# A change to a kernel

A Trainium2 kernel in raw Bass. Each change is traced through the code before it is run; then its result is given, and at the end why.

## The inputs

From the reference program:

~~~python
kernel_name = 'mk_flamingo_gated_d4_seqx_r8_8ae23c'
~~~

The reference program's inputs, by name, type and shape:

~~~text
x: float32 [128, 64, 128]
ctx_1024: float32 [128, 64, 128]
mask_BxS_ik0: int32 [128, 64]
mask_Bx1xSxS2_ik1: int32 [128, 1, 64, 64]
mask_BxS2_ik1: int32 [128, 64]
g_xattn: float32 [4]
g_ffn: float32 [4]
L0_xattn_igate_w: float32 [8, 384]
L0_xattn_igate_b: float32 [8]
L0_xattn_fgate_w: float32 [8, 384]
L0_xattn_fgate_b: float32 [8]
L0_xattn_norm_w: float32 [128]
L0_ffn_w1_w: float32 [512, 128]
L0_ffn_w1_s: float32 [512]
L0_ffn_w2_w: float32 [512, 128]
L0_ffn_w2_s: float32 [512]
L0_ffn_h1_w: float32 [512, 512]
L0_ffn_h1_s: float32 [512]
L0_ffn_h2_w: float32 [512, 512]
L0_ffn_h2_s: float32 [512]
L0_ffn_w3_w: float32 [128, 512]
L0_ffn_w3_s: float32 [128]
L1_xattn_wq: float32 [128, 128]
L1_xattn_bq: float32 [128]
L1_xattn_wk: float32 [128, 128]
L1_xattn_bk: float32 [128]
L1_xattn_wv: float32 [128, 128]
L1_xattn_bv: float32 [128]
L1_xattn_wo: float32 [128, 128]
L1_xattn_bo: float32 [128]
L1_ffn_w_gate: float32 [384, 128]
L1_ffn_w_up: float32 [384, 128]
L1_ffn_w_down: float32 [128, 384]
L2_xattn_W_out: float32 [128, 128]
L2_xattn_b_out: float32 [128]
L2_ffn_Wg: float32 [8, 128, 128]
L2_ffn_Wu: float32 [8, 128, 128]
L2_ffn_Wd: float32 [8, 128, 128]
L2_ffn_Wr: float32 [128, 8]
L2_ffn_temperature: float32 [1]
L3_xattn_Wq_w: float32 [128, 128]
L3_xattn_Wq_b: float32 [128]
L3_xattn_Wk_w: float32 [128, 128]
L3_xattn_Wk_b: float32 [128]
L3_ffn_wqkv: float32 [2, 128, 1536]
L3_ffn_q_scale: float32 [2, 64]
L3_ffn_k_scale: float32 [2, 64]
L3_ffn_wo: float32 [2, 512, 128]
L3_ffn_ln_g: float32 [2, 128]
L3_ffn_ln_b: float32 [2, 128]
L3_ffn_w1: float32 [2, 128, 682]
L3_ffn_b1: float32 [2, 682]
L3_ffn_w2: float32 [2, 341, 128]
L3_ffn_b2: float32 [2, 128]
~~~

## The kernel

This version passes the check below. Parts that the changes do not touch are left out, as marked.

~~~python
from contextlib import ExitStack
import numpy as np
import concourse.bass as bass
from concourse import mybir
F32 = mybir.dt.float32
BF16 = mybir.dt.bfloat16
I32 = mybir.dt.int32
I16 = mybir.dt.int16
ALU = mybir.AluOpType
ACT = mybir.ActivationFunctionType
AX = mybir.AxisListType.X
P = 128
S = 64
NB = 128
NT = NB * S // P
PAIRS = NT // 2
CH = 512
# ... lines 18 to 24 left out
class Stage:
# ... lines 26 to 34 left out
    def sb(self, name, shape, dt=F32):
        return self.stack.enter_context(self.nc.sbuf_tensor(f"{self.name}_{name}", list(shape), dt))
    def two(self, name, shape, dt=F32):
        return [self.sb(f"{name}{j}", shape, dt) for j in range(2)]
    def sem(self, name):
        self.sems.append(self.nc.alloc_semaphore(f"{self.name}_{name}"))
        return self.sems[-1]
    def counter(self, name, start=1):
        sem = self.sem(name)
# ... lines 44 to 47 left out
def at(it, j, lag, work, pairs=PAIRS):
# ... lines 49 to 51 left out
def steps(eng, step, pairs=PAIRS):
    for it in (-1, 0):
# ... lines 54 to 58 left out
    for it in (pairs - 1, pairs):
# ... lines 60 to 62 left out
BEFORE = 4
def done(it, j, back=0):
    return it * 4 + j + 1 + BEFORE - back
def ahead(it, j, more):
    later = done(it, j, -more)
    return min(later, NT + BEFORE) if isinstance(it, int) else later
def at4(it, j, lag, work, quads=QUADS):
    quad, j = it + (j + lag) // 4, (j + lag) % 4
    if not isinstance(quad, int) or 0 <= quad < quads:
        work(quad, j)
def steps4(eng, step, quads=QUADS):
    for it in (-1, 0):
# ... lines 75 to 79 left out
    for it in (quads - 1, quads):
        for j in range(4):
            step(it, j)
def setup(nc, m, d):
    LOADS = 4
    part = NT // LOADS
    with Stage(nc, "setup") as st:
        loaded, filled = st.sem("loaded"), st.sem("filled")
        x_in = [st.sem(f"x_in{n}") for n in range(LOADS)]
# ... lines 89 to 116 left out
def norm_header(nc, m, name, s6=None):
    s6 = m.S6 if s6 is None else s6
    with Stage(nc, name) as st:
        delta, spread = st.sb("delta", [P, NT]), st.sb("spread", [P, NT])
        step, rooted = st.sem("step"), st.sem("rooted")
# ... lines 122 to 148 left out
def repeat_heads(ap, h):
    return ap[:, None, :].broadcast_to([ap.shape[0], h, ap.shape[1]])
def gated_memory(nc, m, d):
    H, W = 8, 16
    KW = H * S
    with Stage(nc, "gates") as st:
        wq, wk, wv = st.sb("wq", [P, 2 * H]), st.sb("wk", [P, 2 * H]), st.sb("wv", [P, 2 * H])
        bias, weights = st.sb("bias", [P, 2 * H]), st.sem("weights")
        xn, xnT, ctxT = (st.two(n, [P, TPC, P]) for n in ("xn", "xnT", "ctxT"))
        ctx_in, normed_x, turned, copied = (st.sem2(n) for n in ("ctx_in", "normed_x", "turned", "copied"))
        summed, biased = st.sem2("summed"), st.sem2("biased")
        joined = st.sem("joined")
        bank = [m.A[j][:, 0:CH].rearrange("p (t k) -> p t k", t=TPC) for j in range(2)]
        sums = [m.B[j][:, 0:TPC * 2 * H].rearrange("p (t h) -> p t h", t=TPC) for j in range(2)]
        with nc.Block() as block:
            @block.sync
# ... lines 165 to 170 stand in the diff
                        sp.dma_start(ctxT[j][:], d["ctxT"][bass.ds(it * 8 + 4 * j, TPC)].rearrange("t p k -> p t k"))\
                          .then_inc(ctx_in[j], 16)
            @block.vector
            def _(dve):
                def norm_x(it, j):
                    dve.wait_ge(turned[j], past(it))
                    normed_chunk(dve, m, xn[j], it * 8 + 4 * j).then_inc(normed_x[j], 1)
# ... lines 178 to 183 left out
                def step(it, j):
                    at(it, j, 1, norm_x, CHUNK_PAIRS)
                    at(it, j, -2, add_bias, CHUNK_PAIRS)
# ... lines 187 to 205 left out
                def step(it, j):
                    at(it, j, 0, turn_x, CHUNK_PAIRS)
                    at(it, j, -1, gates, CHUNK_PAIRS)
# ... lines 209 to 215 left out
                def step(it, j):
                    at(it, j, 0, copy_x, CHUNK_PAIRS)
                steps(act, step, CHUNK_PAIRS)
    with Stage(nc, "decay") as st:
        f0, l0 = st.sb("f0", [P, NT, H]), st.sb("l0", [P, NT, H])
        step, logged, cum = st.sem("step"), st.sem("logged"), st.sem("cum")
        forget = m.gate[:, :, H:2 * H]
        flat = lambda x: x[:].rearrange("p t h -> p (t h)")
        with nc.Block() as block:
# ... lines 225 to 230 stand in the diff
                sums = m.A[0][:, 0:NT * H].rearrange("p (t h) -> p t h", t=NT)
                dve.tensor_copy(m.fsum[:], sums)
# ... lines 233 to 243 left out
    with Stage(nc, "memory") as st:
        xn, qT, ctxT = st.two("xn", [P, P]), st.two("qT", [P, P]), st.two("ctxT", [P, P])
# ... lines 246 to 248 left out
        vd = st.two("vd", [P, 2, H // 2, 2, W + 1])
# ... lines 250 to 255 left out
        ctx_in, ctx2_in, normed_x, turned, copied = (e[n] for n in ("ctx_in", "ctx2_in", "normed_x", "turned", "copied"))
        ones_set = st.sem("ones_set")
# ... lines 258 to 300 left out
                    dve.tensor_reduce(top[j][:], z, AX, ALU.max).then_inc(e["max_done"][j], 1)
# ... lines 302 to 327 left out
                def step(it, j):
                    at(it, j, -1, weigh)
                    at(it, j, 2, norm_x)
                    at(it, j, -2, outputs)
                    at(it, j, 0, shift)
# ... lines 333 to 349 left out
                def step(it, j):
                    at(it, j, -1, copy_c)
                    at(it, j, 1, copy_x)
                    at(it, j, 0, exps)
# ... lines 354 to 392 left out
                def step(it, j):
                    at(it, j, 0, decays)
                    at(it, j, 0, scores)
                    at(it, j, -1, turn_c)
                    at(it, j, 1, turn_x)
                    at(it, j, -1, mix)
# ... lines 399 to 403 left out
        loaded, scaled = st.sem("loaded"), st.sem("scaled")
# ... lines 405 to 429 left out
                    dve.tensor_scalar(var[j][:], var[j][:], 1.0 / W, 1e-5, ALU.mult, ALU.add).then_inc(n["spread"][j], 1)
# ... lines 431 to 436 left out
                    dve.tensor_tensor(xs, xs, out[j][:], ALU.add).then_inc(n["added"][j], 1)
# ... lines 438 to 442 left out
                def step(it, j):
                    at(it, j, 0, variance, CHUNK_PAIRS)
                    at(it, j, 1, center, CHUNK_PAIRS)
                    at(it, j, 0, invert, CHUNK_PAIRS)
                    at(it, j, -2, update, CHUNK_PAIRS)
# ... lines 448 to 457 left out
                def step(it, j):
                    at(it, j, 0, root, CHUNK_PAIRS)
                    at(it, j, 1, square, CHUNK_PAIRS)
# ... lines 461 to 475 left out
        last = normed(dve, m, dst[:, t], first + t)
# ... lines 477 to 481 left out
        normed_x, turned, copied, placed = (st.sem2(n) for n in ("normed_x", "turned", "copied", "placed"))
        routed, kept = st.sem2("routed"), st.sem2("kept")
        bank = [m.A[j][:, 0:CH].rearrange("p (t k) -> p t k", t=TPC) for j in range(2)]
# ... lines 485 to 501 left out
                def step(it, j):
                    at(it, j, 1, norm_x, CHUNK_PAIRS)
                    if router:
                        at(it, j, -2, keep, CHUNK_PAIRS)
# ... lines 506 to 520 left out
                def step(it, j):
                    at(it, j, 0, turn, CHUNK_PAIRS)
                    if router:
                        at(it, j, -1, route, CHUNK_PAIRS)
# ... lines 525 to 535 left out
                def step(it, j):
                    at(it, j, 0, copy_x, CHUNK_PAIRS)
# ... lines 538 to 550 left out
        last = dve.bn_stats(m.S6[:, first + k, :], m.X[:, first + k, :])
    return last
def l0_ffn(nc, m, d, own):
    F = 4
    xnT = own.enter_context(nc.sbuf_tensor("l0f_xnT", [P, NT, P], F32))
    sb = lambda n, shape: own.enter_context(nc.sbuf_tensor(f"l0f_{n}", shape, F32))
# ... lines 557 to 568 left out
        down, scaled_y, added = st.sem2("down"), st.sem2("scaled_y"), st.sem2("added")
# ... lines 570 to 632 left out
def l2_ffn(nc, m, d, own):
    E = 8
    LOWER, UPPER, CENTER = 0.5 - float(np.log(4.0 / 3.0)), 0.5, 1.0 / float(np.e)
    xnT = own.enter_context(nc.sbuf_tensor("l2f_xnT", [P, NT, P], F32))
    wr = own.enter_context(nc.sbuf_tensor("l2f_wr", [P, E], F32))
    mix = own.enter_context(nc.sbuf_tensor("l2f_mix", [P, NT, E], F32))
# ... lines 639 to 641 left out
        loaded = st.sem("loaded")
# ... lines 643 to 656 left out
        step, exped = st.sem("step"), st.sem("exped")
# ... lines 658 to 706 left out
    with Stage(nc, "l2f") as st:
        gate, hid = st.two("gate", [P, 2, CH]), st.two("hid", [P, 2, CH])
        up, silued, hidden, down = (st.sem2(n) for n in ("up", "silued", "hidden", "down"))
        added = [st.counter(f"added{j}", TPC + 1) for j in range(2)]
        def used(experts):
            return (experts + 1) * TPC + 1
        bank = lambda j, e, n: (m.A, m.B)[e % 2][j][:, n * CH:n * CH + CH]
        with nc.Block() as block:
# ... lines 715 to 739 left out
                def step(it, e):
                    if exists(it):
                        expand(it, e, 0)
                    if exists(before(it, e)[0]):
                        contract(*before(it, e), 1)
                    if exists(it):
                        expand(it, e, 1)
                        contract(it, e, 0)
# ... lines 748 to 756 left out
            def _(dve):
# ... lines 758 to 769 left out
                def measure(it, j):
# ... lines 771 to 774 left out
                def step(it, e):
                    if exists(it):
                        multiply(it, e, 0)
                    if exists(before(it, e)[0]):
                        add(*before(it, e), 1)
                        if e == 0:
                            measure(it - 1, 1)
                    if exists(it):
                        multiply(it, e, 1)
                        add(it, e, 0)
                        if e == E - 1:
                            measure(it, 0)
                each_expert(dve, step)
def attention16(nc, m, d, name, projected, gate_at):
    H, W = 16, 8
    E, R = 4, 4
# ... lines 791 to 803 stand in the diff
                      ((wq, "wq"), (wk, "wk"), (wv, "wv"), (bq, "bq"), (bk, "bk"))]
            loads += [(bv[:], d[f"{name}_bv"][0:1, :].rearrange("o c -> c o"))]
# ... lines 806 to 815 stand in the diff
        vd = [st.sb(f"vd{j}", [P, 2, G, 2, W + 1]) for j in range(4)]
# ... lines 817 to 828 stand in the diff
        s = s_banks[:, :, 0:E * S]
        s_heads = s.rearrange("p r (e k) -> p r e k", e=E)
# ... lines 831 to 841 stand in the diff
                for tile, src in loads:
# ... lines 843 to 849 stand in the diff
                        for u in range(2):
                            sp.dma_start(ctx2[j][u * S:u * S + S], d["ctx"][:, bass.ds(t * 2, 2), :])\
                              .then_inc(ctx2_in[j], 16)
                def step(it, j):
                    at4(it, j, 4, load_ctx)
                steps4(sp, step)
            @block.gpsimd
            def _(pool):
# ... lines 858 to 860 left out
                def spread_k(it, j):
# ... lines 862 to 867 left out
                    pool.tensor_tensor(kx[j % 2][:], k[:, :, None, :].broadcast_to([P, 2, E, S]),
                                       head_of_4[:, None, :, None].broadcast_to([P, 2, E, S]), ALU.mult)\
                        .then_inc(spread, 1)
                def apart(it, j):
                    pool.wait_ge(ctx2_in[j], it * 32 + 32)
                    pool.wait_ge(mixed, done(it, j, 4))
                    by_pair = lambda x: x.rearrange("p b (g u w) -> p (b g) u w", g=G, u=2)
                    pool.tensor_tensor(vd[j][:, :, :, :, 0:W].rearrange("p b g u w -> p (b g) u w"),
# ... lines 876 to 886 stand in the diff
                def norm_x(it, j):
                    dve.wait_ge(turned, done(it, j, 2))
                    normed(dve, m, xn[j % 2][:], it * 4 + j).then_inc(normed_x, 1)
                def shift(it, j):
                    dve.wait_ge(scored, done(it, j))
                    dve.tensor_reduce(top[j % 2][:], s_heads, AX, ALU.max).then_inc(max_done, 1)
                    dve.wait_ge(max_done, done(it, j))
                    dve.wait_ge(p_turned, done(it, j, 2))
                    dve.tensor_tensor(prob[j % 2][:].rearrange("p (r e) k -> p r e k", r=R), s_heads,
                                      top[j % 2][:, :, :, None].broadcast_to([P, R, E, S]), ALU.subtract)\
                       .then_inc(shifted, 1)
                def outputs(it, j):
                    dve.wait_ge(mixed, done(it, j))
                    dve.reciprocal(inv[j % 2][:], out[:, :, W]).then_inc(inverted, 1)
                    dve.wait_ge(inverted, done(it, j))
                    dve.wait_ge(o_turned, done(it, j, 2))
                    dve.tensor_tensor(per_head(o[j % 2][:], H, W), out[:, :, 0:W], spread_heads(inv[j % 2][:], W),
                                      ALU.mult).then_inc(o_done, 1)
# ... lines 905 to 910 stand in the diff
                    t = it * 4 + j
# ... lines 912 to 919 stand in the diff
                    for b in range(2):
# ... lines 921 to 939 stand in the diff
            def _(act):
# ... lines 941 to 947 stand in the diff
                    act.wait_ge(p_turned, done(it, j))
# ... lines 949 to 964 stand in the diff
                    act.activation(prob[j % 2][:], prob[j % 2][:], ACT.Exp, scale=by).then_inc(exped, 1)
                def set_q(it, j):
# ... lines 967 to 972 stand in the diff
                act.wait_ge(loaded, 16 * len(loads))
# ... lines 974 to 980 stand in the diff
                    if projected:
                        at4(it, j, 2, copy_x)
                        at4(it, j, 2, set_k)
                        at4(it, j, 2, keep_v)
                    at4(it, j, 0, exps)
                    if projected:
                        at4(it, j, 2, set_q)
                steps4(act, step)
            @block.tensor
# ... lines 990 to 1000 stand in the diff
                    for r in range(R):
                        for b in range(2):
                            rows_of, c = slice(r * 32, r * 32 + 32), slice(b * S, b * S + S)
                            last = pe.matmul(s[c, r], qT[j % 2][rows_of, c], kx[j % 2][rows_of, b],
                                             start=projected, stop=True)
                    last.then_inc(scored, 1)
                def turn_o(it, j):
# ... lines 1008 to 1014 stand in the diff
                    pe.wait_ge(p_copied, done(it, j, 1))
                    p = prob[j % 2][:].rearrange("p h k -> p (h k)")
                    for g in range(G):
                        last = pe.transpose(turned_p[:, g * P:g * P + P], p[:, g * P:g * P + P], m.ident[:])
                    last.then_inc(p_turned, 1)
# ... lines 1020 to 1035 stand in the diff
                    pe.matmul(x_in, wq[:], xnT[j % 2][:], start=True, stop=True).then_inc(q_made, 1)
                def mix(it, j):
                    pe.wait_ge(values, done(it, j))
                    pe.wait_ge(o_copied if projected else o_done, done(it, j, 1))
                    pe.wait_ge(p_copied, done(it, j))
                    for g in range(G):
                        for b in range(2):
                            last = pe.matmul(mixes[b * S:b * S + S, g * NW:(g + 1) * NW],
                                             pT[j % 2][:, g, b * S:b * S + S],
                                             vd[j][:, b, g].rearrange("p u w -> p (u w)"), start=True, stop=True)
# ... lines 1046 to 1077 stand in the diff
def l2_xattn(nc, m, d, own):
    attention16(nc, m, d, "l2x", False, 2)
def l3_xattn(nc, m, d, own):
    with Stage(nc, "l3x") as st:
        wq, wk, bq, bk = st.sb("wq", [P, P]), st.sb("wk", [P, P]), st.sb("bq", [P, 1]), st.sb("bk", [P, 1])
        raw = st.sb("raw", [P, NT, S], I32)
        factor, extra = st.sb("factor", [P, NT, S]), st.sb("extra", [P, NT, S])
        loads = [(wq, "l3x_wq"), (wk, "l3x_wk"), (bq, "l3x_bq"), (bk, "l3x_bk"), (raw, "l3x_mask")]
        xn, xnT, qT, kT = (st.two(n, [P, P]) for n in ("xn", "xnT", "qT", "kT"))
        ctxT = st.sb("ctxT", [P, NT, P])
# ... lines 1088 to 1091 left out
        loaded, masked, zeroed = st.sem("loaded"), st.sem("masked"), st.sem("zeroed")
# ... lines 1093 to 1095 left out
            st.sem2(n) for n in ("ctx_in", "normed_x", "turned", "copied", "proj", "q_set", "scored",
                                 "times", "plus", "max_done", "exped", "p_turned", "p_copied", "mixed",
                                 "inverted", "gated", "added"))
# ... lines 1099 to 1107 left out
                                 d["ctxT"][bass.ds(part * tiles, tiles)].rearrange("t p k -> p t k"))\
# ... lines 1109 to 1148 left out
                def step(it, j):
                    at(it, j, 2, norm_x)
                    at(it, j, -2, update)
                    at(it, j, -1, invert)
                    at(it, j, 0, weigh)
                    at(it, j, -2, measure)
# ... lines 1155 to 1181 left out
                def step(it, j):
                    at(it, j, 1, set_qk)
                    at(it, j, -1, copy_p)
                    at(it, j, 2, copy_x)
                    at(it, j, 0, exps)
# ... lines 1187 to 1214 left out
                def step(it, j):
                    at(it, j, 1, project)
                    at(it, j, 0, scores)
                    at(it, j, -1, turn_p)
                    at(it, j, 2, turn_x)
                    at(it, j, -1, mix)
# ... lines 1221 to 1223 left out
        own, all_ = st.sb("own", [P, 1]), st.sb("all", [P, 1])
        own_max, all_max, step = st.sem("own_max"), st.sem("all_max"), st.sem("step")
# ... lines 1226 to 1241 left out
    sb = lambda n, s, dt=F32: own.enter_context(nc.sbuf_tensor("l1f_" + n, s, dt))
# ... lines 1243 to 1254 left out
        loaded, step, turned, ready = st.sem("loaded"), st.sem("step"), st.sem("turned"), st.sem("ready")
# ... lines 1256 to 1305 left out
        normed_x, rounded, quantized, turned, copied = (
            st.sem2(n) for n in ("normed_x", "rounded", "quantized", "turned", "copied"))
        bank = [m.A[j][:, 0:CH].rearrange("p (t k) -> p t k", t=TPC) for j in range(2)]
# ... lines 1309 to 1317 left out
                def step(it, j):
                    at(it, j, 1, norm_x, CHUNK_PAIRS)
                    at(it, j, 0, quantize, CHUNK_PAIRS)
# ... lines 1321 to 1329 left out
                def step(it, j):
                    at(it, j, 0, turn, CHUNK_PAIRS)
# ... lines 1332 to 1341 left out
                def step(it, j):
                    at(it, j, 1, scale_and_round, CHUNK_PAIRS)
                    at(it, j, 0, copy_x, CHUNK_PAIRS)
                steps(act, step, CHUNK_PAIRS)
    with Stage(nc, "l1f_ugmax") as st:
        made, seen = st.sem2("made"), st.sem2("seen")
# ... lines 1348 to 1368 left out
    def done(c, o):
        return c * F + o + 1 + F
# ... lines 1371 to 1388 left out
        made, up_rounded, gate_rounded, up_kept, gate_kept, siged, rounded, clipped, seen = (
            st.counter(n, F) for n in ("made", "up_rounded", "gate_rounded", "up_kept", "gate_kept", "siged", "rounded",
                                    "clipped", "seen"))
        times, spread = [st.counter(f"times{o}") for o in range(F)], st.counter("spread")
# ... lines 1393 to 1415 left out
                def step(c, o):
                    lagging(c, 0, round_both, o)
                    lagging(c, -1, sigmoid, o)
# ... lines 1419 to 1440 left out
                def step(c, o):
                    lagging(c, 0, keep, o, gate_rounded, gr, gateq, gate_kept)
                    lagging(c, -1, round_sigmoid, o)
                    lagging(c, 0, keep, o, up_rounded, ur, upq, up_kept)
                    lagging(c, -1, clip_sigmoid, o)
                    lagging(c, -2, find, o)
                    lagging(c, -1, multiply_sigmoid, o)
# ... lines 1448 to 1460 left out
            step = st.sem("step")
# ... lines 1462 to 1476 left out
        siged, rounded, clipped, h_rounded, kept, product, seen = (
            st.counter(n, F) for n in ("siged", "rounded", "clipped", "h_rounded", "kept", "product", "seen"))
        times, spread = [st.counter(f"times{o}") for o in range(F)], st.counter("spread")
# ... lines 1480 to 1491 left out
                def step(c, o):
                    lagging(c, 0, sigmoid, o)
                    lagging(c, -1, round_h, o)
# ... lines 1495 to 1520 left out
                def step(c, o):
                    lagging(c, 0, round_sigmoid, o)
                    lagging(c, -2, find, o)
                    lagging(c, 0, clip_sigmoid, o)
                    lagging(c, -1, multiply, o)
                    lagging(c, 0, multiply_sigmoid, o)
# ... lines 1527 to 1541 left out
        multiplied, rounded, quantized, down, added = (
            st.sem2(n) for n in ("multiplied", "rounded", "quantized", "down", "added"))
# ... lines 1544 to 1563 left out
                def step(it, j):
                    at(it, j, 1, multiply, CHUNK_PAIRS)
                    at(it, j, 0, quantize, CHUNK_PAIRS)
                    at(it, j, -1, update, CHUNK_PAIRS)
# ... lines 1568 to 1576 left out
                def step(it, j):
                    at(it, j, 1, scale_and_round, CHUNK_PAIRS)
# ... lines 1579 to 1589 left out
                def step(it, j):
                    at(it, j, 0, contract, CHUNK_PAIRS)
                steps(pe, step, CHUNK_PAIRS)
HEADS3, W3 = 8, 64
INNER = HEADS3 * W3
HID3 = int(P * 4 * 2 / 3)
PARTS3 = [(n, min(P, HID3 - n)) for n in range(0, HID3, P)]
def local_attention(nc, m, d, y, layer):
    G = HEADS3 // 2
    with Stage(nc, f"la{layer}") as st:
        wq, wk, wv = (st.sb(n, [P, INNER]) for n in ("wq", "wk", "wv"))
        wo = st.sb("wo", [P, G, P])
        cos, sin = st.sb("cos", [P, 2, W3]), st.sb("sin", [P, 2, W3])
        by, by_swapped = st.sb("by", [P, 2, W3]), st.sb("by_swapped", [P, 2, W3])
        loads = [(wq, d["l3f_wq"][layer]), (wk, d["l3f_wk"][layer]), (wv, d["l3f_wv"][layer]),
# ... lines 1605 to 1607 left out
        sq, scaled, turned, sines = (st.two(n, [P, 2, INNER]) for n in ("sq", "scaled", "turned", "sines"))
        length, rlen = st.two("length", [P, 2 * HEADS3]), st.two("rlen", [P, 2 * HEADS3])
        error = st.two("error", [P, 2 * HEADS3])
        qkT = st.two("qkT", [P, 2, G, P])
        vd = [st.sb(f"vd{j}", [P, 2, G, W3 + 1]) for j in range(4)]
        prob, pT = st.two("prob", [P, G, 2, S]), st.two("pT", [P, G, P])
        top, inv = st.two("top", [P, 2, G]), st.two("inv", [P, 2, G])
        o, oT = st.two("o", [P, INNER]), st.two("oT", [P, G, P])
        loaded, ready, ones_set, tiles_free, lengths_seen = (
            st.sem(n) for n in ("loaded", "ready", "ones_set", "tiles_free", "lengths_seen"))
# ... lines 1618 to 1629 stand in the diff
        banks = lambda x: x[:].rearrange("p (u c) -> p u c", u=2)
        sim = banks(tried)[:, :, 0:G * S].rearrange("p u (g k) -> p u g k", g=G)
        turned_p = banks(tried)[:, :, G * S:CH]
        out = banks(used)[:, :, 0:G * (W3 + 1)].rearrange("p u (g w) -> p u g w", g=G)
        turned_o, projected = used[:, 0:CH], used[:, CH:CH + P]
# ... lines 1635 to 1639 left out
        with nc.Block() as block:
            @block.sync
            def _(sp):
# ... lines 1643 to 1650 left out
                sp.wait_ge(ones_set, 8)
                def step(it, j):
                    at4(it, j, 4, shift_in)
                steps4(sp, step)
            @block.scalar
            def _(act):
# ... lines 1657 to 1663 stand in the diff
                    act.activation(rlen[j % 2][:], length[j % 2][:], ACT.Ln, scale=65536.0).then_inc(logged, 1)
                    act.wait_ge(logged, done(it, j))
                    act.activation(rlen[j % 2][:], rlen[j % 2][:], ACT.Exp, scale=-0.5).then_inc(rooted, 1)
                def copy_p(it, j):
                    act.wait_ge(p_turned, done(it, j))
                    act.wait_ge(mixed, done(it, j, 2))
                    act.copy(pT[j % 2][:].rearrange("p (n g) q -> p n (g q)", n=2), turned_p).then_inc(p_copied, 1)
                def copy_o(it, j):
# ... lines 1672 to 1677 left out
                def values(it, j):
# ... lines 1679 to 1692 left out
                def step(it, j):
                    at4(it, j, 0, copy_qk)
                    at4(it, j, -1, copy_p)
                    at4(it, j, -2, copy_o)
                    at4(it, j, 4, copy_h)
                    at4(it, j, 1, values)
                    at4(it, j, 0, exps)
                    at4(it, j, 3, squares)
                    at4(it, j, 2, root)
# ... lines 1702 to 1747 left out
                def step(it, j):
                    at4(it, j, 2, cosines)
                    at4(it, j, 2, sine_terms)
                    at4(it, j, 0, shift)
                    at4(it, j, -2, add)
                    at4(it, j, 2, lengths)
                    at4(it, j, -1, outputs)
# ... lines 1755 to 1785 left out
                def step(it, j):
                    at4(it, j, 1, refine)
                    at4(it, j, 1, scale)
                    at4(it, j, 2, rotate)
                    at4(it, j, 2, floor)
                steps4(pool, step)
            @block.tensor
            def _(pe):
# ... lines 1794 to 1808 left out
                def turn_o(it, j):
# ... lines 1810 to 1818 left out
                def scores(it, j):
# ... lines 1820 to 1831 left out
                    last.then_inc(scored, 1)
                def project(it, j):
# ... lines 1834 to 1836 left out
                    last.then_inc(out_done, 1)
                def turn_h(it, j):
                    pe.wait_ge(h_in[j], it * 48 + 48)
                    pe.wait_ge(qk_copied, done(it, j, 4))
# ... lines 1841 to 1847 stand in the diff
                                             hT[j][:, b * S:b * S + S],
                                             wv[:].rearrange("p (g u w) -> p g u w", g=G, u=2)[:, :, u],
                                             start=True, stop=True)
                    last.then_inc(v_made, 1)
                def mix(it, j):
                    pe.wait_ge(v_kept, done(it, j))
                    pe.wait_ge(added, done(it, j, 1))
                    pe.wait_ge(p_copied, done(it, j))
# ... lines 1856 to 1862 left out
                    last.then_inc(mixed, 1)
                pe.wait_ge(loaded, 16 * len(loads))
                pe.wait_ge(ones_set, 8)
                def step(it, j):
# ... lines 1867 to 1874 stand in the diff
                    at4(it, j, -1, mix)
                steps4(pe, step)
def gated_gelu(nc, m, d, y, layer):
    with Stage(nc, f"gg{layer}") as st:
# ... lines 1879 to 1882 left out
        loads = [(w1, "l3f_w1"), (w2, "l3f_w2"), (b1, "l3f_b1"), (b2, "l3f_b2"), (lg, "l3f_lg"), (lb, "l3f_lb")]
# ... lines 1884 to 1888 left out
        loaded, ready = st.sem("loaded"), st.sem("ready")
        (moved, h_set, stat, parts, terms, aggregated, rooted, normed_h, turned, copied, up, gelued, hidden, down, added) = (
            st.sem2(n) for n in ("moved", "h_set", "stat", "parts", "terms", "aggregated", "rooted", "normed_h", "turned",
                                 "copied", "up", "gelued", "hidden", "down", "added"))
        A0, A1 = [x[:, 0:CH] for x in m.A], [x[:, CH:2 * CH] for x in m.A]
        B0, B1 = [x[:, 0:CH] for x in m.B], [x[:, CH:2 * CH] for x in m.B]
# ... lines 1895 to 1946 left out
                def step(it, j):
                    at(it, j, -2, add, CHUNK_PAIRS)
                    at(it, j, 1, shift_in, CHUNK_PAIRS)
                    at(it, j, 1, moments, CHUNK_PAIRS)
                    at(it, j, 0, lambda it, j: products(it, j, (0,)), CHUNK_PAIRS)
                    at(it, j, 1, normalize, CHUNK_PAIRS)
                    at(it, j, 0, lambda it, j: products(it, j, range(1, F)), CHUNK_PAIRS)
# ... lines 1954 to 1975 left out
                def step(it, j):
                    at(it, j, 0, gelus, CHUNK_PAIRS)
                    at(it, j, 1, copy_h, CHUNK_PAIRS)
# ... lines 1979 to 2009 left out
                def step(it, j):
                    at(it, j, 1, move, CHUNK_PAIRS)
                    at(it, j, 0, expand, CHUNK_PAIRS)
                    at(it, j, 1, turn, CHUNK_PAIRS)
                    at(it, j, -1, contract, CHUNK_PAIRS)
# ... lines 2015 to 2034 left out
class Memory:
    def __init__(self, nc, ctx):
        def sb(name, shape, dt=F32):
            return ctx.enter_context(nc.sbuf_tensor(name, list(shape), dt))
        self.X = sb("X", [P, NT, P])
        self.S6 = sb("S6", [P, NT, 6])
        self.mean, self.rstd = sb("mean", [P, NT]), sb("rstd", [P, NT])
        self.ident, self.ident_bf = sb("ident", [P, P]), sb("ident_bf", [P, P], BF16)
# ... lines 2043 to 2045 left out
        self.eye64 = sb("eye64", [P, S])
        self.causal, self.causal_bf = sb("causal", [P, S]), sb("causal_bf", [P, S], BF16)
# ... lines 2048 to 2053 stand in the diff
        self.A = [self.A_all[:, j * 1024:(j + 1) * 1024] for j in range(2)]
        self.B = [ctx.enter_context(nc.psum_tensor(f"B{j}", [P, 1024], F32)) for j in range(2)]
def store(nc, m, d):
    with Stage(nc, "store") as st:
        stored = st.sem("stored")
# ... lines 2059 to 2063 left out
def program(nc, d, stages=None):
    with ExitStack() as ctx:
        m = Memory(nc, ctx)
        setup(nc, m, d)
        for n, stage in enumerate(STAGES):
            if stages is None or n in stages:
                norm_header(nc, m, f"norm{n}")
                with ExitStack() as own:
                    stage(nc, m, d, own)
        store(nc, m, d)
def l0_xattn(nc, m, d, own):
# ... lines 2075 to 2080 stand in the diff
    i, b = np.arange(P) % S, np.arange(P) // S
    same = b[:, None] == b[None, :]
# ... lines 2083 to 2106 left out
    both = lambda t: np.ascontiguousarray(np.tile(np.stack([t * scale, t / scale], axis=1), (2, 1, 1)).astype(f))
# ... lines 2108 to 2183 left out
~~~

## The check

Each version is built for the chip and then run in the instruction-level simulator with its race detector on. The run must end, and the outputs must be finite and agree with the reference within bounds. A version can fail by a data race, a semaphore race, a deadlock, NaN or inf, wrong values, a read of memory that it has not written, or a refusal by the build. The simulator fills memory that was never written with NaN and refuses most reads of bytes that still belong to an earlier tile.

## Change 1, to the kernel above

~~~diff
--- before.py
+++ after.py
@@ -165,6 +165,9 @@
             def _(sp):
                 for tile, src in ((wq, "l0_gate_q"), (wk, "l0_gate_k"), (wv, "l0_gate_v"), (bias, "l0_gate_b")):
                     sp.dma_start(tile[:], d[src]).then_inc(weights, 16)
+                by_pair = d["l2x_mask"].rearrange("q (t b) k -> b q t k", b=2)
+                for b in range(2):
+                    sp.dma_start(m.mask_raw[b * S:b * S + S], by_pair[b]).then_inc(m.mask_in, 16)
                 with sp.Fori(0, CHUNK_PAIRS) as it:
                     for j in range(2):
                         sp.wait_ge(summed[j], past(it))
@@ -225,6 +228,8 @@
             @block.vector
             def _(dve):
                 dve.scalar_tensor_tensor(f0[:], forget, -1.0, forget, ALU.mult, ALU.min).then_inc(step, 1)
+                dve.wait_ge(m.mask_in, 32)
+                dve.tensor_scalar(m.masks[:], m.mask_raw[:], 0, -1e20, ALU.is_equal, ALU.mult)
                 dve.wait_ge(logged, 2)
                 dve.scalar_tensor_tensor(f0[:], forget, 0.0, l0[:], ALU.min, ALU.subtract).then_inc(step, 1)
                 dve.wait_ge(cum, 1)
@@ -791,13 +796,13 @@
     G = H // 2
     NW = 2 * (W + 1)
     with Stage(nc, name) as st:
-        wo, bo = st.sb("wo", [P, P]), st.sb("bo", [1, P])
+        wo, bo, shift_by = st.sb("wo", [P, P]), st.sb("bo", [1, P]), st.sb("shift_by", [P, P])
         head_of_4 = st.sb("head_of_4", [P, E])
         loads = [(wo[:], d[f"{name}_wo"]), (bo[:], d[f"{name}_bo"])]
         if projected:
             wq, wk, wv = st.sb("wq", [P, P]), st.sb("wk", [P, P]), st.sb("wv", [P, P])
-            wv_apart = st.sb("wv_apart", [P, 2, P])
             bq, bk, bv = st.sb("bq", [P, 1]), st.sb("bk", [P, 1]), st.sb("bv", [P, 1])
+            bv_wide = st.sb("bv_wide", [P, P])
             rows = st.sb("rows", [P, NB], I32)
             scale = st.sb("scale", [P, NT])
             loads += [(x[:], d[f"{name}_{n}"]) for x, n in
@@ -806,10 +811,6 @@
             loads += [(rows[b * S:b * S + S], d[f"{name}_mask"]) for b in range(2)]
             xnT, kT = st.two("xnT", [P, P]), st.two("kT", [P, P])
         else:
-            raw = st.sb("raw", [P, NT, S], I32)
-            masks = st.sb("masks", [P, NT, S], BF16)
-            of_pair = d[f"{name}_mask"].rearrange("q (t b) k -> b q t k", b=2)
-            loads += [(raw[b * S:b * S + S], of_pair[b]) for b in range(2)]
             ctx2 = [st.sb(f"ctx2{j}", [P, 2, P]) for j in range(4)]
         xn, ctxT = st.two("xn", [P, P]), [st.sb(f"ctxT{j}", [P, P]) for j in range(4)]
         qT, kx = st.two("qT", [P, P]), st.two("kx", [P, 2, E, S])
@@ -817,12 +818,12 @@
         prob, pT = st.two("prob", [P, H, S]), st.two("pT", [P, G, P])
         top, inv = st.two("top", [P, R, E]), st.two("inv", [P, H])
         o, oT = st.two("o", [P, P]), st.two("oT", [P, P])
-        loaded, masked, ones_set, biased = (st.sem(n) for n in ("loaded", "masked", "ones_set", "biased"))
+        loaded, masked, ones_set, biased, seen = (st.sem(n) for n in ("loaded", "masked", "ones_set", "biased", "seen"))
         ctx_in, ctx2_in = ([st.sem(f"{n}{j}") for j in range(4)] for n in ("ctx_in", "ctx2_in"))
-        (normed_x, turned, copied, q_made, k_set, q_set, spread, values, scored, max_done, shifted, exped, p_turned,
+        (normed_x, moved, turned, v_made, copied, q_made, k_set, q_set, spread, values, scored, max_done, shifted, exped, p_turned,
          p_copied, mixed, inverted, o_done, o_turned, o_copied, out_done, updated, added) = (
             st.counter(n, BEFORE) for n in (
-                "normed_x", "turned", "copied", "q_made", "k_set", "q_set", "spread", "values", "scored", "max_done",
+                "normed_x", "moved", "turned", "v_made", "copied", "q_made", "k_set", "q_set", "spread", "values", "scored", "max_done",
                 "shifted", "exped", "p_turned", "p_copied", "mixed", "inverted", "o_done", "o_turned", "o_copied",
                 "out_done", "updated", "added"))
         s_banks = m.A_all[:].rearrange("p (r c) -> p r c", r=R)
@@ -831,11 +832,11 @@
         turned_p, mixes, inputs = m.B[0], m.B[1][:, 0:CH], m.B[1][:, CH:2 * CH]
         out = mixes[:, 0:G * NW].rearrange("p (h w) -> p h w", h=H)
         if projected:
-            turned_o, y_out = mixes[:, G * NW:G * NW + P], s_banks[:, R - 1, E * S:E * S + P]
+            turned_o, y_out = mixes[:, G * NW:G * NW + P], inputs[:, P:2 * P]
         else:
             turned_o, y_out = inputs[:, P:2 * P], inputs[:, 2 * P:3 * P]
-        x_in, k_out, v_out = inputs[:, 0:P], inputs[:, P:2 * P], inputs[:, 2 * P:4 * P]
-        n_masked = 6 if projected else 2
+        x_in, k_out, v_out = inputs[:, 0:P], inputs[:, P:2 * P], inputs[:, 2 * P:3 * P]
+        n_masked = 2 + 7 * projected
         with nc.Block() as block:
             @block.sync
             def _(sp):
@@ -843,7 +844,7 @@
                     sp.dma_start(tile, src).then_inc(loaded, 16)
                 def load_ctx(it, j):
                     t = it * 4 + j
-                    sp.wait_ge(turned if projected else spread, done(it, j, 4))
+                    sp.wait_ge(v_made if projected else spread, done(it, j, 4))
                     sp.dma_start(ctxT[j][:], d["ctxT"][t]).then_inc(ctx_in[j], 16)
                     if not projected:
                         sp.wait_ge(values, done(it, j, 4))
@@ -876,11 +877,17 @@
                                        by_pair(ctx2[j][:]),
                                        m.half[:, None, :, None].broadcast_to([P, 2 * G, 2, W]), ALU.mult)\
                         .then_inc(values, 1)
+                def move_x(it, j):
+                    t = it * 4 + j
+                    pool.wait_ge(normed_x, done(it, j))
+                    pool.sem_inc(seen, 1)
+                    pool.tensor_tensor(m.X[:, t, :], m.X[:, t, :], shift_by[:], ALU.add).then_inc(moved, 1)
                 pool.wait_ge(masked, n_masked)
                 def step(it, j):
                     at4(it, j, 1, spread_k)
                     if not projected:
                         at4(it, j, 1, apart)
+                    at4(it, j, 2, move_x)
                 steps4(pool, step)
             @block.vector
             def _(dve):
@@ -905,6 +912,9 @@
                 def update(it, j):
                     t = it * 4 + j
                     dve.wait_ge(out_done, done(it, j))
+                    dve.wait_ge(moved, done(it, j))
+                    if projected:
+                        dve.wait_ge(q_set, ahead(it, j, 5))
                     dve.scalar_tensor_tensor(m.X[:, t, :], y_out, m.tanh_g[:, gate_at:gate_at + 1], m.X[:, t, :],
                                              ALU.mult, ALU.add).then_inc(added, 1)
                 def measure(it, j):
@@ -912,8 +922,11 @@
                     dve.wait_ge(added, done(it, j))
                     dve.bn_stats(m.S6[:, t, :], m.X[:, t, :])
                 if projected:
-                    dve.memset(wv_apart[:], 0.0).then_inc(masked, 1)
+                    for j in range(4):
+                        dve.memset(vd[j][:, :, :, :, 0:W], 0.0).then_inc(masked, 1)
                 dve.wait_ge(loaded, 16 * len(loads))
+                if projected:
+                    dve.tensor_copy(bv_wide[:], bv[:].broadcast_to([P, P])).then_inc(masked, 1)
                 dve.tensor_tensor(head_of_4[:], m.head_of_8[:, 0:E], m.head_of_8[:, E:2 * E], ALU.add)\
                    .then_inc(masked, 1)
                 if projected:
@@ -921,19 +934,17 @@
                         half = slice(b * S, b * S + S)
                         dve.tensor_scalar(scale[half], rows[half].rearrange("q (t b) -> q b t", b=2)[:, b], 0,
                                           float(W) ** -0.5, ALU.not_equal, ALU.mult).then_inc(masked, 1)
-                    dve.wait_ge(masked, 4)
-                    for u in range(2):
-                        split = lambda x: x.rearrange("p (g u w) -> p g u w", g=G, u=2)[:, :, u]
-                        dve.tensor_copy(split(wv_apart[:, u]), split(wv[:])).then_inc(masked, 1)
-                    dve.wait_ge(biased, 1)
-                    dve.tensor_tensor(bo[:], bo[:], x_in[0:1, :], ALU.add).then_inc(biased, 1)
-                else:
-                    dve.tensor_scalar(masks[:], raw[:], 0, -1e20, ALU.is_equal, ALU.mult).then_inc(masked, 1)
-                def step(it, j):
+                dve.wait_ge(biased, 1)
+                dve.tensor_scalar(shift_by[:], x_in, m.tanh_g[:, gate_at:gate_at + 1], None, ALU.mult)\
+                   .then_inc(masked, 1)
+                def step(it, j):
+                    if projected:
+                        at4(it, j, -4, update)
                     at4(it, j, 0, shift)
-                    at4(it, j, -2, update)
-                    at4(it, j, -1, outputs)
-                    at4(it, j, -2, measure)
+                    if not projected:
+                        at4(it, j, -3, update)
+                    at4(it, j, -2, outputs)
+                    at4(it, j, -4 if projected else -3, measure)
                     at4(it, j, 3, norm_x)
                 steps4(dve, step)
             @block.scalar
@@ -941,7 +952,7 @@
                 def copy_o(it, j):
                     act.wait_ge(o_turned, done(it, j))
                     if not projected:
-                        act.wait_ge(turned, ahead(it, j, 4))
+                        act.wait_ge(turned, ahead(it, j, 5))
                     act.wait_ge(out_done, done(it, j, 2))
                     act.copy(oT[j % 2][:], turned_o).then_inc(o_copied, 1)
                 def copy_p(it, j):
@@ -949,16 +960,19 @@
                     act.wait_ge(mixed, done(it, j, 2))
                     act.copy(pT[j % 2][:].rearrange("p g q -> p (g q)"), turned_p[:]).then_inc(p_copied, 1)
                 def copy_x(it, j):
-                    act.wait_ge(turned, done(it, j))
+                    act.wait_ge(v_made, done(it, j))
                     act.wait_ge(q_made, done(it, j, 2))
                     act.copy(xnT[j % 2][:], x_in).then_inc(copied, 1)
                 def set_k(it, j):
                     act.wait_ge(spread, done(it, j, 2))
                     act.activation(kT[j % 2][:], k_out, ACT.Identity, bias=bk[:]).then_inc(k_set, 1)
                 def keep_v(it, j):
+                    act.wait_ge(v_made, done(it, j))
                     act.wait_ge(mixed, done(it, j, 4))
-                    act.copy(vd[j][:, :, :, :, 0:W].rearrange("p b g u w -> p (b g u) w"),
-                             v_out.rearrange("p (n w) -> p n w", w=W)).then_inc(values, 1)
+                    for u in range(2):
+                        r = slice(u * S, u * S + S)
+                        last = act.copy(vd[j][r, :, :, u, 0:W], v_out[r].rearrange("p (b g w) -> p b g w", b=2, g=G))
+                    last.then_inc(values, 1)
                 def exps(it, j):
                     by = scale[:, bass.ds(it * 4 + j, 1)] if projected else float(P) ** -0.5
                     act.wait_ge(shifted, done(it, j))
@@ -967,6 +981,7 @@
                     act.wait_ge(q_made if projected else turned, done(it, j))
                     act.wait_ge(scored, done(it, j, 2))
                     if projected:
+                        act.wait_ge(out_done, done(it, j, 5) if not isinstance(it, int) else max(done(it, j, 5), BEFORE))
                         act.activation(qT[j % 2][:], x_in, ACT.Identity, bias=bq[:]).then_inc(q_set, 1)
                     else:
                         act.copy(qT[j % 2][:], x_in).then_inc(q_set, 1)
@@ -974,7 +989,7 @@
                 act.wait_ge(masked, n_masked)
                 act.wait_ge(ones_set, 8)
                 def step(it, j):
-                    at4(it, j, -2, copy_o)
+                    at4(it, j, -3, copy_o)
                     if not projected:
                         at4(it, j, 2, set_q)
                     at4(it, j, -1, copy_p)
@@ -990,11 +1005,9 @@
             def _(pe):
                 def scores(it, j):
                     pe.wait_ge(shifted, done(it, j, 1))
-                    if projected:
-                        pe.wait_ge(added, done(it, j, 3))
-                    else:
+                    if not projected:
                         for r in range(R):
-                            pe.matmul(s[:, r], m.ident_bf[:], repeat_heads(masks[:, it * 4 + j, :], E),
+                            pe.matmul(s[:, r], m.ident_bf[:], repeat_heads(m.masks[:, it * 4 + j, :], E),
                                       start=True, stop=False)
                     pe.wait_ge(spread, done(it, j))
                     pe.wait_ge(q_set, done(it, j))
@@ -1008,7 +1021,7 @@
                     pe.wait_ge(o_done, done(it, j))
                     if not projected:
                         pe.wait_ge(added, done(it, j, 1))
-                        pe.wait_ge(q_set, ahead(it, j, 3))
+                        pe.wait_ge(q_set, ahead(it, j, 4))
                     pe.transpose(turned_o, o[j % 2][:], m.ident[:]).then_inc(o_turned, 1)
                 def turn_p(it, j):
                     pe.wait_ge(exped, done(it, j))
@@ -1020,16 +1033,17 @@
                 def turn_x(it, j):
                     pe.wait_ge(normed_x, done(it, j))
                     pe.wait_ge(q_set, done(it, j, 1))
-                    if projected:
-                        pe.wait_ge(ctx_in[j], it * 16 + 16)
-                        pe.matmul(k_out, wk[:], ctxT[j][:], start=True, stop=True)
-                        for b in range(2):
-                            for u in range(2):
-                                pe.matmul(v_out[u * S:u * S + S, b * P:b * P + P], ctxT[j][:, b * S:b * S + S],
-                                          wv_apart[:, u], start=True, stop=True)
-                    else:
-                        pe.wait_ge(added, done(it, j, 5))
+                    pe.wait_ge(added, done(it, j, 6) if not isinstance(it, int) else max(done(it, j, 6), BEFORE))
                     pe.transpose(x_in, xn[j % 2][:], m.ident[:]).then_inc(turned, 1)
+                def make_kv(it, j):
+                    pe.wait_ge(ctx_in[j], it * 16 + 16)
+                    pe.matmul(k_out, wk[:], ctxT[j][:], start=True, stop=True)
+                    for b in range(2):
+                        for u in range(2):
+                            last = pe.matmul(v_out[u * S:u * S + S, b * S:b * S + S], ctxT[j][:, b * S:b * S + S],
+                                             wv[:].rearrange("p (g u w) -> p g u w", g=G, u=2)[:, :, u],
+                                             start=True, stop=True)
+                    last.then_inc(v_made, 1)
                 def project_q(it, j):
                     pe.wait_ge(copied, done(it, j))
                     pe.wait_ge(values, done(it, j))
@@ -1046,32 +1060,30 @@
                     last.then_inc(mixed, 1)
                 def project_o(it, j):
                     pe.wait_ge(o_copied, done(it, j))
-                    if projected:
-                        pe.wait_ge(shifted, ahead(it, j, 2))
-                    else:
-                        pe.wait_ge(q_set, ahead(it, j, 4))
-                    pe.matmul(y_out, m.ones_row[:], bo[:], start=True, stop=False)
-                    pe.matmul(y_out, oT[j % 2][:], wo[:], start=False, stop=True).then_inc(out_done, 1)
+                    pe.wait_ge(values if projected else q_set, ahead(it, j, 5))
+                    pe.wait_ge(added, done(it, j, 1))
+                    pe.matmul(y_out, oT[j % 2][:], wo[:], start=True, stop=True).then_inc(out_done, 1)
                 pe.wait_ge(loaded, 16 * len(loads))
+                last = pe.matmul(x_in, m.ones_row[:], bo[:], start=True, stop=not projected)
+                if projected:
+                    pe.wait_ge(masked, 5)
+                    last = pe.matmul(x_in, bv_wide[:], wo[:], start=False, stop=True)
+                last.then_inc(biased, 1)
                 pe.wait_ge(masked, n_masked)
                 pe.wait_ge(ones_set, 8)
-                if projected:
-                    pe.matmul(x_in[0:1, :], bv[:], wo[:], start=True, stop=True).then_inc(biased, 1)
-                    pe.wait_ge(biased, 2)
                 def step(it, j):
                     at4(it, j, 0, scores)
-                    at4(it, j, -2, turn_o)
+                    at4(it, j, -3, turn_o)
                     if not projected:
                         at4(it, j, 2, turn_x)
                     at4(it, j, -1, turn_p)
                     if projected:
                         at4(it, j, 2, turn_x)
-                    else:
-                        at4(it, j, -2, project_o)
-                    at4(it, j, -1, mix)
+                        at4(it, j, 2, make_kv)
+                    at4(it, j, -2, mix)
                     if projected:
-                        at4(it, j, -2, project_o)
                         at4(it, j, 2, project_q)
+                    at4(it, j, -3, project_o)
                 steps4(pe, step)
 def l1_xattn(nc, m, d, own):
     attention16(nc, m, d, "l1x", True, 1)
@@ -1618,12 +1630,12 @@
         h_in = [st.sem(f"h_in{j}") for j in range(4)]
         (h_turned, h_copied, qk_made, squared, summed, floored, logged, rooted, root_squared, unit_made, factor_made,
          refined, scaled_qk, cosed, sined,
-         rotated, qk_turned, qk_copied, v_made, v_kept, scored, max_done, shifted, exped, p_turned, p_copied, mixed,
+         rotated, qk_turned, q_copied, qk_copied, v_made, v_kept, scored, max_done, shifted, exped, p_turned, p_copied, mixed,
          inverted, o_done, o_turned, o_copied, out_done, added) = (
             st.counter(n, BEFORE) for n in (
                 "h_turned", "h_copied", "qk_made", "squared", "summed", "floored", "logged", "rooted",
                 "root_squared", "unit_made", "factor_made", "refined",
-                "scaled_qk", "cosed", "sined", "rotated", "qk_turned", "qk_copied", "v_made", "v_kept", "scored",
+                "scaled_qk", "cosed", "sined", "rotated", "qk_turned", "q_copied", "qk_copied", "v_made", "v_kept", "scored",
                 "max_done", "shifted", "exped", "p_turned", "p_copied", "mixed", "inverted", "o_done", "o_turned",
                 "o_copied", "out_done", "added"))
         made, keyed, tried, used = m.A[0], m.A[1], m.B[0], m.B[1]
@@ -1657,7 +1669,9 @@
                 def copy_qk(it, j):
                     act.wait_ge(qk_turned, done(it, j))
                     act.wait_ge(scored, done(it, j, 2))
-                    act.copy(qkT[j % 2][:].rearrange("p n g q -> p (n g q)"), keyed[:]).then_inc(qk_copied, 1)
+                    act.copy(qkT[j % 2][:, 0].rearrange("p g q -> p (g q)"), keyed[:, 0:CH]).then_inc(q_copied, 1)
+                    act.copy(qkT[j % 2][:, 1].rearrange("p g q -> p (g q)"), keyed[:, CH:2 * CH])\
+                        .then_inc(qk_copied, 1)
                 def root(it, j):
                     act.wait_ge(floored, done(it, j))
                     act.wait_ge(scaled_qk, done(it, j, 2))
@@ -1841,7 +1855,7 @@
                     pe.wait_ge(h_copied, done(it, j, 1))
                     pe.transpose(turned_h, hs[j][:], m.ident[:]).then_inc(h_turned, 1)
                 def make_v(it, j):
-                    pe.wait_ge(qk_copied, done(it, j, 1))
+                    pe.wait_ge(q_copied, done(it, j, 1))
                     for b in range(2):
                         for u in range(2):
                             last = pe.matmul(made_v[u * S:u * S + S, b * G * W3:(b + 1) * G * W3],
@@ -1867,8 +1881,8 @@
                     at4(it, j, 0, turn_qk)
                     at4(it, j, -1, turn_p)
                     at4(it, j, -2, turn_o)
+                    at4(it, j, 1, make_v)
                     at4(it, j, 4, turn_h)
-                    at4(it, j, 1, make_v)
                     at4(it, j, 0, scores)
                     at4(it, j, -2, project)
                     at4(it, j, 3, make_qk)
@@ -2048,6 +2062,7 @@
         self.half = sb("half", [P, 2])
         self.head8 = sb("head8", [P, 8])
         self.head_of_8 = sb("head_of_8", [P, 8])
+        self.masks, self.mask_in = sb("masks", [P, NT, S], BF16), nc.alloc_semaphore("mask_in")
         self.gates, self.tanh_g = sb("gates", [P, 8]), sb("tanh_g", [P, 8])
         self.ones_row = sb("ones_row", [1, P])
         self.A_all = ctx.enter_context(nc.psum_tensor("A", [P, 2048], F32))
@@ -2075,6 +2090,7 @@
     sb = lambda n, s: own.enter_context(nc.sbuf_tensor(n, s, F32))
     m.gate, m.fsum, m.a = sb("gate", [P, NT, 16]), sb("fsum", [P, NT, 8]), sb("a", [P, NT, 8])
     m.h = sb("h", [P, NT, P])
+    m.mask_raw = own.enter_context(nc.sbuf_tensor("mask_raw", [P, NT, S], I32))
     gated_memory(nc, m, d)
 STAGES = [l0_xattn, l0_ffn, l1_xattn, l1_ffn, l2_xattn, l2_ffn, l3_xattn, l3_ffn]
 def shape_constants():
~~~

### Trace

1. The hunks in order.
- l0 gates, sync: two DMAs fill `m.mask_raw`, with `mask_in` +16 each.
- decay, vector: wait for 32, then write `m.masks`.
- attention16 setup: adds `shift_by`, `bv_wide`, `seen`, `moved`, `v_made`; drops `wv_apart`, `raw`, `masks`. Projected `y_out` moves to `inputs[:, P:2P]`, the columns of `k_out`; `v_out` shrinks to 128 columns; `n_masked` becomes 9 or 2.
- sync: ctxT reuse waits on `v_made`.
- pool: `move_x` adds `shift_by` to X.
- vector: new waits in `update`, vd memsets, `bv_wide`, `shift_by`, new lags.
- scalar: copy_o at lag -3, split keep_v, and an `out_done` wait in set_q.
- tensor: prelude bias, make_kv, lags, waits.
- local attention: `q_copied` split from `qk_copied`, and make_v ahead of turn_h.
- Memory, l0_xattn: `masks`, `mask_in`, `mask_raw`.

2. Masks. Who writes `m.masks` before the layer 2 scores? The two DMAs cover partitions 0-63 and 64-127 of [128,64,64]; only they raise `mask_in`, so `wait_ge(m.mask_in, 32)` needs both in full. The Trainium skill's DMA page says only the full increment means the data landed, and 32 is the full count of both. `mask_in` is outside every Stage. `mask_raw` lives in l0's `own`, which outlives the decay stage. The scores come several blocks later. Values and dtypes are those of the removed line.

3. Space. `m.masks` keeps 64*64*2 = 8192 bytes per partition for the whole program and `mask_raw` adds 16384 in l0 only, while l2 loses both. The printed l0 residents (X 32 KiB, h 32 KiB, gate/fsum/a 8 KiB) leave ample room. The ffn stages' big tiles are left out, so no total can be formed.

4. `masked` counts, projected: memsets 1-4, `bv_wide` 5, `head_of_4` 6, scale 7-8, `shift_by` 9. This equals 2+7. PE's wait for 5 is met by DVE's fifth increment. Non-projected: `head_of_4` 1, `shift_by` 2. All are DVE increments in order, so no other engine can meet a wait.

5. Prelude. `ones_row` [1,128] with bo gives bo on each row; `bv_wide` [128,128] times wo adds bv@wo. start=True/False accumulates in `x_in` with no matmul between. DVE waits `biased` 1 and multiplies by `tanh_g`; PE and ACT wait `masked` 9 before touching `x_in` again. Cycle? PE needs masked 5, which precedes DVE's wait on `biased`. None.

6. Is the result the same? Softmax weights sum to one, so bv contributes bv@wo; X gets tanh*(bo+bv@wo) from pool and tanh*y from `update`. Could norm_x see the shifted X? `move_x` waits `normed_x` of that tile, `update` waits `moved`, and measure follows `added`. `seen` is only incremented. The pool operands are all SBUF.

7. vd. For u, rows u*64.. receive [b,g,w] = 2*8*8 = 128 columns from `v_out[r]`; make_kv writes 64 columns per b from wv's parity u, [128,8,8]. The opposite parity stays zero from the memset, which ACT orders through `masked`. The memset AP has four free extents 2,8,2,8 with strides 144,18,9,1; the first three fold into one stride, so it is legal in form. The ones column is outside 0:W. `last.then_inc(values, 1)` follows both copies on ACT, a strict FIFO.

8. Projected, step n (lag 0 tile n, m=n+2). PE: scores n, turn_o n-3, turn_p n-1, turn_x m, make_kv m, mix n-2, project_q m, project_o n-3. ACT: copy_o n-3, copy_p n-1, copy_x m, set_k m, keep_v m, exps n, set_q m. DVE: update n-4, shift n, outputs n-2, measure n-4, norm_x n+3.

9. Does `y_out` over `k_out` clash, or do two engines meet in the inputs bank? turn_x(m) waits `q_set`(m-1) and `added` done(m,6), i.e. tile n-4. ACT reads after `v_made`(m). project_q waits `copied` and `values`(m). project_o(n-3) comes later on PE, with `values` ahead 5 = tile n+2, so set_k has read `k_out`. set_q waits `out_done`(m-5)=n-3, after both PE writes. update(n-3) waits `q_set` ahead 5 = n+2, after ACT's read. turn_x(n+3) waits `added`(n-3). The bank passes PE, ACT, PE, ACT, DVE, PE, each link a semaphore; the alias is ordered.

10. First trips: set_q(5) waits max(5,4)=5, given by project_o(0) in step 3, where PE has already run project_q(5). update(0) runs in step 4 on q_set 10, tile 5. turn_x(6) waits added 5. Middle, n=20: update(16) needs out_done 21 (step 19) and q_set 26 (tile 21, step 19). Last: set_q(63) in step 61 waits out_done 63, tile 58, project_o in step 61; project_o(63) in step 66 has `values` capped at 68 and added 67. update(63) is in step 67, quad 16 j 3, still in the epilogue. No cycle.

11. Does keep_v(m) wait on something behind it? It needs mixed(n-2), which is before project_q on PE and needs only o_copied(n-3), values(n-2), p_copied(n-2). It closes, and vd's slot (n+2)%4 is the one just freed. pT: copy_p(n-1) waits mixed(n-3), same parity. ctxT: load n+4 waits v_made(n). The mixes bank: turn_o waits o_done(n-3), mix waits o_copied(n-3), outputs waits mixed. The s banks lost `y_out`, so the dropped `added` wait is not needed there; `shifted` guards them.

12. Non-projected. turn_o(n-3) waits added(n-4), q_set(n+1); turn_x(n+2) follows; copy_o waits turned(n+2); set_q(n+2) next on ACT; project_o waits q_set(n+2) and o_copied; update(n-3) waits out_done; the next turn_o waits added(n-3). Exclusive again. DVE: shift(n), update(n-3), which needs PE's last item of step n; that needs o_done(n-3) and normed_x(n+2), both from DVE step n-1. No cycle.

13. Local attention. `q_copied` covers keyed columns 0-511 and `qk_copied` still ends both copies. make_v waits only for the first. The definitions of `made_v` and `turned_h` are left out; `made_v` is 2*4*64 = 512 columns, one full bank. Nothing printed puts it in the second half. turn_h keeps its `qk_copied` wait, and ACT runs copy_qk before copy_h and values, so the swap makes no cycle.

14. Weighing: no fault follows from printed lines. The riskiest new access is `y_out` over `k_out` in the inputs bank, closed by `added` done(it,j,6) in turn_x, `out_done` in set_q and `q_set` ahead 5 in update. The residue is the hidden space total and `made_v`'s placement. The version is expected to pass.

Verdict before the run: it passes the check (chance of passing: 83 in 100).

### Result

The version passed the check. It also gave the right result on a Trainium2 chip.

## Why change 1 passed

A near version failed with a data race:

~~~text
PsumBankConflict: PSUM bank conflict (core 0): PE WRITE(B1) and the earlier DVE READ(B1) both use PSUM bank 7, partitions 0-31, and nothing orders them: the earlier instruction is DVE instruction #1651 and engine PE is only synchronized with DVE instructions through #1649.
[cut]
~~~

From that version to this one:

~~~diff
--- before.py
+++ after.py
@@ -1062,4 +1062,5 @@
                     pe.wait_ge(o_copied, done(it, j))
                     pe.wait_ge(values if projected else q_set, ahead(it, j, 5))
+                    pe.wait_ge(added, done(it, j, 1))
                     pe.matmul(y_out, oT[j % 2][:], wo[:], start=True, stop=True).then_inc(out_done, 1)
                 pe.wait_ge(loaded, 16 * len(loads))
~~~

The riskiest place is `y_out` in `inputs`, half of `m.B[1]`: PE writes it in `project_o`, DVE reads it in `update`. The deciding rule, from the message and the Trainium skill's PSUM page, is that two engines on one bank and quadrant need an order.

With projection, PE runs `project_o` of tile n-3 in step n, and DVE reads tile n-4 in the same step. While it runs, `turn_x` of tile n+2 comes earlier on PE and waits for `added` of tile n-4. It ends with tile 63, in step 61. In step 62, `project_o` of tile 59 needs only `o_copied` and the capped `values`, neither of which implies `update` of tile 58. The line `pe.wait_ge(added, done(it, j, 1))` waits for 63, exactly that update.

The near version lacks this line. Its message names a PE write after a DVE read on bank 7, with PE synchronized through #1649 and the read at #1651. Likely #1649 is the product in `outputs` of tile 59 (`o_done`), the next instruction is `bn_stats` of tile 57, and #1651 is `update` of tile 58. The message does not name the tiles. Without projection, `turn_o` already waits for `added` of the previous tile.

The trace in hindsight. Step 9 decided it: it picked the right bank and the pass followed, but it missed the line that matters at the end. Its link "turn_x(n+3) waits `added`(n-3)" exists only while n+3 is at most 63. Step 14 is false in "closed by `added` done(it,j,6) in turn_x": for `project_o` of tiles 59 to 63 no `turn_x` runs, and the wait in `project_o` closes them. Step 10 recounts correctly "added 67" for tile 63 but draws nothing from it. Step 3 could not form the space total and step 13 rested on the left-out `made_v` definition; the pass settles that the build found room and the simulator saw no fault there, and the chip run gave the right result.

To carry over. When a PSUM region is guarded by a wait inside another pipelined step, check the trips after that step has stopped, and look for a direct wait between the last reader and the next writer of the region.
